# A change to a kernel

A Trainium2 kernel in Tile. Each change is traced through the code before it is run; then its result is given, and at the end why.

## The reference

~~~python
import numpy as np
import jax
import jax.numpy as jnp
def _softmax(x, axis=-1):
    return jax.nn.softmax(x, axis=axis)
def _gelu(x):
    return jax.nn.gelu(x, approximate=True)
def _silu(x):
    return jax.nn.silu(x)
def _sigmoid(x):
    return jax.nn.sigmoid(x)
def _layernorm(x, axis=-1, eps=1e-5):
    m = jnp.mean(x, axis=axis, keepdims=True)
    v = jnp.var(x, axis=axis, keepdims=True)
    return (x - m) / jnp.sqrt(v + eps)
def _scatter_add(tgt, idx, src, axis=0):
    return tgt.at[idx].add(src)
def _segment_sum(src, seg, n):
    return jax.ops.segment_sum(src, seg, n)
kernel_name = 'mk_rec_standalone_d1_rec_9f20fc'
def setup_inputs(seed: int = 0):
    np.random.seed(seed)
    _w = jnp.asarray
    def _rec_inputs():
        import jax
        import jax.numpy as jnp
        _rk = jax.random.key(seed)
        r_sparse_embedding = -9.29491e-06 + 0.100016 * jax.random.normal(jax.random.fold_in(_rk, 1), (1024, 39, 64), jnp.float32)
        return r_sparse_embedding
    r_sparse_embedding = _rec_inputs()
    def _L0_rec_setup():
        import jax, jax.numpy as jnp
        import numpy as np
        B, F, E = (2048, 39, 64)
        HID = [64, 64, 64]
        def _cin_layer(Xk, X0, W, b):
            O = W.shape[0]
            Hk, Fdim = (Xk.shape[1], X0.shape[1])
            Wr = W.reshape(O, Hk, Fdim)
            return jnp.einsum('bhe,bfe,ohf->boe', Xk, X0, Wr) + b[None, :, None]
        key = jax.random.key(seed)
        ks = jax.random.split(key, 10)
        x = jax.random.normal(ks[0], (B, F, E), dtype=jnp.float32) * 0.1
        in0, in12 = (F * F, F * HID[0])
        W0 = jax.random.normal(ks[1], (HID[0], in0), dtype=jnp.float32) * 0.02
        b0 = jnp.zeros((HID[0],), dtype=jnp.float32)
        W1 = jax.random.normal(ks[2], (HID[1], in12), dtype=jnp.float32) * 0.02
        b1 = jnp.zeros((HID[1],), dtype=jnp.float32)
        W2 = jax.random.normal(ks[3], (HID[2], in12), dtype=jnp.float32) * 0.02
        b2 = jnp.zeros((HID[2],), dtype=jnp.float32)
        fc_w = jax.random.normal(ks[4], (1, sum(HID)), dtype=jnp.float32) * 0.05
        fc_b = jnp.zeros((1,), dtype=jnp.float32)
        return {'sparse_embedding': x, 'W0': W0, 'b0': b0, 'W1': W1, 'b1': b1, 'W2': W2, 'b2': b2, 'fc_w': fc_w, 'fc_b': fc_b}
    _L0_rec_all = _L0_rec_setup()
    _L0_rec_in = {k: v for k, v in _L0_rec_all.items() if k in ('W0', 'b0', 'W1', 'b1', 'W2', 'b2', 'fc_w', 'fc_b', )}
    del _L0_rec_all
    return {
        "r_sparse_embedding": r_sparse_embedding,
        "L0_rec_W0": _L0_rec_in["W0"],
        "L0_rec_b0": _L0_rec_in["b0"],
        "L0_rec_W1": _L0_rec_in["W1"],
        "L0_rec_b1": _L0_rec_in["b1"],
        "L0_rec_W2": _L0_rec_in["W2"],
        "L0_rec_b2": _L0_rec_in["b2"],
        "L0_rec_fc_w": _L0_rec_in["fc_w"],
        "L0_rec_fc_b": _L0_rec_in["fc_b"],
    }
def reference(r_sparse_embedding, L0_rec_W0, L0_rec_b0, L0_rec_W1, L0_rec_b1, L0_rec_W2, L0_rec_b2, L0_rec_fc_w, L0_rec_fc_b):
    import jax
    import jax.numpy as jnp
    def _L0_rec_ref(sparse_embedding, W0, b0, W1, b1, W2, b2, fc_w, fc_b):
        import jax, jax.numpy as jnp
        import numpy as np
        B, F, E = (2048, 39, 64)
        HID = [64, 64, 64]
        def _cin_layer(Xk, X0, W, b):
            O = W.shape[0]
            Hk, Fdim = (Xk.shape[1], X0.shape[1])
            Wr = W.reshape(O, Hk, Fdim)
            return jnp.einsum('bhe,bfe,ohf->boe', Xk, X0, Wr) + b[None, :, None]
        X0 = sparse_embedding
        Xk = X0
        outs = []
        for W, b in ((W0, b0), (W1, b1), (W2, b2)):
            Xk = _cin_layer(Xk, X0, W, b)
            outs.append(Xk.sum(axis=-1))
        cin_output = jnp.concatenate(outs, axis=-1)
        return cin_output @ fc_w.T + fc_b
    y = _L0_rec_ref(r_sparse_embedding, L0_rec_W0, L0_rec_b0, L0_rec_W1, L0_rec_b1, L0_rec_W2, L0_rec_b2, L0_rec_fc_w, L0_rec_fc_b)
    return y
~~~

## The kernel

This version passes the check below. Parts that the changes do not touch are left out, as marked.

~~~python
from contextlib import ExitStack
import concourse.bass as bass
import concourse.tile as tile
from concourse import mybir
from concourse._compat import with_exitstack
F32 = mybir.dt.float32
I32 = mybir.dt.int32
AF = mybir.ActivationFunctionType
ALU = mybir.AluOpType
AX = mybir.AxisListType
B, F, E, H = 1024, 39, 64, 64
FH = F * H
FT = F + 1
NG = 3
K = NG * F
NX = 128 - K
NT = 5
STEP = (0, 2, 2, 3, 1)
BASE = (0, 35, 11, 1, 17)
OFFSET = (0, 1, 3, 2, -1)
ONLY = 9
PAIRS = ((0, 1), (0, 2), (3, 1), (3, 2), (0, 4), (3, 4))
NPAIR = len(PAIRS)
SQUARE = 32
NCHUNK = NPAIR + 2
MM = 512
SUB = 1024
BLK = 2048
NA = 10
NQ = NA // 2
NW = 3
NF = F // NW
BB = BLK // E
SB = SUB // E
NBLK = B // BB
NTAB = 3
NY = 3
TILES = 4
ROWS = 128 // TILES
NPART = NBLK // 2
WHOLE = (0, 1, NPART - 1)
SHIFT = (0, 1, 2, 3, 7, 11, 15, 19)
NK, NG5 = 4, 5
REST = F - ROWS
LEFT = len(SHIFT)
RIGHT = LEFT + 1
NSLOT = RIGHT + NG5
ODD = NK * NG5 + NK
LINEAR = ODD + 1
NTURN = (LINEAR + TILES) // TILES
YB = B // 4
U_STEPS = ((10, -29), (20, -8), (23, -2), (25, -36), (28, 32))
V_STEPS = ((0, -3), (20, 6), (25, 33), (28, -35), (31, -39))
def label(i, row):
    if row < K:
        return (row % F + BASE[i] + STEP[i] * (row // F)) % F
    e = row - K
    if i == NT - 1 and e < ONLY:
        return F
    return 3 * e + (e >= ONLY) + (e > ONLY) + OFFSET[i]
def small_labels(r):
    u = 4 + r + 2 * min(r, 23) + sum(by for at, by in U_STEPS if r >= at)
    return u, u + sum(by for at, by in V_STEPS if r >= at)
# ... lines 64 to 70 left out
    runs = []
# ... lines 72 to 90 left out
RUNS = [
    split([(label(i, row), label(k, row)) for row in range(128)], _taken) for i, k in PAIRS
]
RUNS.append(split([small_labels(r) for r in range(SQUARE)], _taken))
RUNS.append(split([(small_labels(r)[0], F) for r in range(SQUARE)], _taken))
# ... lines 96 to 98 left out
def cin_kernel(ctx: ExitStack, tc: tile.TileContext, x, w0t, b0, w1, b1, w2, b2, fc_w, fc_b, out):
    nc = tc.nc
    PSUM = bass.MemoryType.PSUM
    DRAM = bass.MemoryType.DRAM
    const = ctx.enter_context(tc.tile_pool(name="const", bufs=1))
    dram = ctx.enter_context(tc.tile_pool(name="dram", bufs=1, space=DRAM))
    prods = ctx.enter_context(tc.tile_pool(name="prods", bufs=4))
    psum = ctx.enter_context(tc.tile_pool(name="psum", bufs=8, space=PSUM))
    ctx.enter_context(tc.manual_schedule())
    xv = x.rearrange("b f e -> f b e")
    xd = [dram.tile([2 * FT, BLK], F32, name=f"xd{k}") for k in range(NTAB)]
    xh = [dram.tile([F, SUB], F32, name=f"xh{k}") for k in range(2)]
    def bank(name):
        return psum.tile([128, MM], F32, name=name, tag="po")
    def load(n, engine=nc.sync):
        first = n % 2 * FT
        engine.dma_start(
            xd[n // 2 % NTAB][first : first + F].rearrange("f (b e) -> f b e", e=E),
            xv[:, n * BB : (n + 1) * BB, :],
        )
    def gather_rows(dst, table, k):
        nc.gpsimd.indirect_dma_start(
            dst, None, table, bass.IndirectOffsetOnAxis(ap=lists[:, k : k + 1], axis=0)
        )
    def tiles_of(n):
        return rt[(n + (n // 2 == NPART - 1)) % 2]
    def roll(n, tiles=range(NT)):
        for i in tiles:
            k = n % 2 * NT + i
            gather_rows(tiles_of(n)[:, i], xd[n // 2 % NTAB][: FT if k < NT else 2 * FT], k)
    def roll_small(n):
        table = xd[n // 2 % NTAB].rearrange("f (t c) -> (f t) c", c=SUB)
        for k, dst in enumerate((ut, vt)):
            gather_rows(dst[n // 2 % 2], table, 2 * NT + k)
    wa = const.tile([128, NCHUNK, 3 * H], F32, name="wa")
    columns = const.tile([128, 3], F32, name="columns")
    v2 = const.tile([128, 128], F32, name="v2")
    v2v = v2.rearrange("p (low s b) -> p low s b", s=2, b=32)
    twice = const.tile([128, H, 2], F32, name="twice")
    b2s = const.tile([H, 1], F32, name="b2s")
    b1s = const.tile([128, 1], F32, name="b1s")
    b0s = const.tile([128, 1], F32, name="b0s")
    fc0s = columns[:, 1:2]
    fcb = const.tile([NY * 32, 1], F32, name="fcb")
    wfin = const.tile([H + F, 1], F32, name="wfin")
    kfin = const.tile([NY * 32, 1], F32, name="kfin")
    lists = const.tile([128, 2 * NT + 2], I32, name="lists")
    seat = const.tile([128, 1], F32, name="seat")
    place = const.tile([128, 1], I32, name="place")
    narrow = const.tile([128, NSLOT], I32, name="narrow")
    rt = [const.tile([128, NT, BLK], F32, name=f"r{k}") for k in range(2)]
    ut = [const.tile([128, SUB], F32, name=f"u{k}") for k in range(2)]
    vt = [const.tile([128, SUB], F32, name=f"v{k}") for k in range(2)]
    ones = const.tile([16, 2, 128], F32, name="ones")
    ones1 = const.tile([16, 2, 128], F32, name="ones1")
    both = const.tile([128, F * FT], F32, name="both")
    pairs = const.tile([128, NCHUNK, 128], F32, name="pairs")
    unit = const.tile([128, 128], F32, name="unit")
    def product(n, c, cols=slice(0, BLK), p=None):
        if p is None:
            p = prods.tile([128, BLK], F32, name="p", tag="p")
        if c < NPAIR:
            i, k = PAIRS[c]
            r = tiles_of(n)
            nc.vector.tensor_tensor(p[:, cols], r[:, i, cols], r[:, k, cols], ALU.mult)
        else:
            nc.vector.tensor_tensor(p[:, 0:SUB], ut[n // 2 % 2], vt[n // 2 % 2], ALU.mult)
        return p
    prep = tc.tile_pool(name="prep", bufs=1)
    with prep as prep:
        w2s = prep.tile([128, FH // 2], F32, name="w2s")
        w1s = prep.tile([128, FH // 2], F32, name="w1s")
        w0s = prep.tile([NW * F, NF * H], F32, name="w0s")
        flat = prep.tile([128, 4, NA, 32], F32, name="flat")
        fcrow = prep.tile([1, 3 * H], F32, name="fcrow")
        fcrow2 = prep.tile([1, 2, H, 2], F32, name="fcrow2")
        fc2 = prep.tile([128, H], F32, name="fc2")
        warm = prep.tile([1, 1], F32, name="warm")
        apart = prep.tile([128, 128], I32, name="apart")
        shifts = prep.tile([128, 3, NT], F32, name="shifts")
        steps_at = prep.tile([128, 2, 5], F32, name="steps_at")
        steps_by = prep.tile([128, 2, 5], F32, name="steps_by")
        lane = prep.tile([128, 1], I32, name="lane")
        parity = prep.tile([128, 2], I32, name="parity")
        mask = prep.tile([128, 2], F32, name="mask")
        nc.vector.memset(ones, 1.0)
        nc.vector.memset(fc2, 0.0)
        nc.vector.memset(v2, 0.0)
        nc.vector.memset(warm, 0.0)
        nc.vector.memset(wfin[0:H], 1.0)
        nc.sync.dma_start(fcrow, fc_w)
        def load_half(k):
            nc.scalar.dma_start(
                xh[k].rearrange("f (b e) -> b f e", e=E), x[k * SB : (k + 1) * SB]
            )
# ... lines 194 to 197 left out
        load_half(1)
        nc.gpsimd.iota(place, pattern=[[0, 1]], base=0, channel_multiplier=1)
        nc.gpsimd.iota(apart, pattern=[[1, 128]], base=0, channel_multiplier=-1)
        nc.scalar.copy(warm, warm)
        nc.scalar.copy(
            pairs.rearrange("p c n -> p (c n)"),
            nc.const_aps.tensor(0.0, (128, NCHUNK * 128), F32),
        )
        pv = [bank("pv") for _ in range(2)]
# ... lines 207 to 209 left out
        small = bank("small")
        def spin(n=1, cols=MM // 2):
            for _ in range(n):
                nc.tensor.matmul(
                    idle[:, 0:cols],
                    nc.const_aps.tensor(1.0, (128, 128), F32),
                    nc.const_aps.tensor(1.0, (128, cols), F32),
                    start=True,
                    stop=True,
                )
        spin()
        tmp = prep.tile([128, 16], F32, name="tmp")
        wide = prep.tile([128, 5, NT], F32, name="wide")
        fields_of = prep.tile([128, NT], F32, name="fields_of")
        used = [0]
        def new():
            used[0] += 1
            return tmp[:, used[0] - 1 : used[0]]
        def step(x, at, by, out=None):
            out = new() if out is None else out
            nc.vector.tensor_scalar(out, x, at, by, ALU.is_ge, ALU.mult)
            return out
        def fused(out, x, scalar, y, op0, op1):
            nc.vector.scalar_tensor_tensor(out, x, scalar, y, op0, op1)
        row, j, f0, late, v, extra = (new() for _ in range(6))
        nc.vector.tensor_scalar(parity[:, 1:2], place, 1, None, ALU.bitwise_and)
        nc.gpsimd.tensor_copy(mask[:, 1:2], parity[:, 1:2])
        nc.gpsimd.tensor_scalar(mask[:, 0:1], mask[:, 1:2], -1.0, 1.0, ALU.mult, ALU.add)
        for i in range(NT):
            at = OFFSET[i] - 3 * K + (0 if i < NT - 1 else -F)
            for k, by in enumerate((STEP[i], BASE[i], at)):
                nc.gpsimd.memset(shifts[:, k, i : i + 1], float(by))
        one = ones[0:1, 0, 0:1]
        def double(dst, src):
            for s in range(2):
                nc.gpsimd.tensor_copy(dst[:, :, s], src)
        def turn(dst, row):
            nc.tensor.matmul(dst, row, one, start=True, stop=True)
        def turn_row(h, at, row, k):
            turn(small[h : h + H, at : at + 1], row[:, k * H : k * H + H])
        def turn_twice(at, row, k):
            turn(small[:, at : at + 1], row[:, k].rearrange("p h s -> p (h s)"))
        double(fcrow2[:, 1], fcrow[:, 2 * H : 3 * H])
        double(fcrow2[:, 0], fcrow[:, H : 2 * H])
        for k, series in enumerate((U_STEPS, V_STEPS)):
            for i, (at, by) in enumerate(series):
                nc.gpsimd.memset(steps_at[:, k, i : i + 1], float(at))
                nc.gpsimd.memset(steps_by[:, k, i : i + 1], float(by))
        bothv = both.rearrange("p (a b) -> p a b", b=FT)
        nc.gpsimd.memset(bothv[0:H, :, F], 0.0)
        for h in (0, H):
            turn_row(h, 1, fcrow, 0)
        for at, k in ((0, 1), (6, 0)):
            turn_twice(at, fcrow2, k)
        turn_row(0, 2, fcrow, 2)
        spin(1, MM // 4)
        nc.vector.tensor_copy(row, place)
        step(row, F, 1.0, j)
        step(row, K + ONLY, 1.0, late)
        fused(j, row, 2.0 * F, j, ALU.is_ge, ALU.add)
        fused(v, row, float(K + ONLY + 1), late, ALU.is_ge, ALU.add)
        step(row, K, 1.0, extra)
        fused(f0, j, -float(F), row, ALU.mult, ALU.add)
        fused(v, row, 3.0, v, ALU.mult, ALU.add)
        nc.vector.tensor_scalar(wide[:, 0], shifts[:, 1], f0, None, ALU.add)
        nc.vector.tensor_scalar(wide[:, 3], shifts[:, 2], v, None, ALU.add)
        fused(wide[:, 1], shifts[:, 0], j, wide[:, 0], ALU.mult, ALU.add)
        nc.vector.tensor_scalar(
            wide[:, 3, NT - 1 : NT], wide[:, 3, NT - 1 : NT], late, float(F), ALU.mult, ALU.add
        )
        nc.vector.tensor_scalar(fc2[:, 0::32], mask, small[:, 0:1], None, ALU.mult)
        step(wide[:, 1], F, -float(F), wide[:, 2])
        nc.vector.tensor_tensor(wide[:, 1], wide[:, 1], wide[:, 2], ALU.add)
        nc.vector.tensor_tensor(wide[:, 4], wide[:, 3], wide[:, 1], ALU.subtract)
        fused(fields_of, wide[:, 4], extra, wide[:, 1], ALU.mult, ALU.add)
        nc.vector.tensor_copy(lists[:, 0:NT], fields_of)
        nc.vector.tensor_scalar(lists[:, NT : 2 * NT], fields_of, float(FT), None, ALU.add)
        def fill_ones(k, engine, src):
            engine.dma_start(xd[k][F::FT].rearrange("r (p c) -> p r c", c=128), src)
        fill_ones(0, nc.gpsimd, ones)
        nc.vector.tensor_scalar(unit, apart, 0, None, ALU.is_equal)
        for h in (0, H):
            rows = slice(h, h + H)
# ... lines 293 to 296 left out
        both_of = prep.tile([128, 2], F32, name="both_of")
        jumps = prep.tile([128, 2], F32, name="jumps")
# ... lines 299 to 312 left out
        blocks = prep.tile([128, 2, 320], F32, name="blocks")
# ... lines 314 to 325 left out
        def turn_w0(k):
            n = min(128, NF * H - k * 128)
            nc.tensor.transpose(
                pw[k // 4][0:n, k % 4 * NW * F : (k % 4 + 1) * NW * F],
                w0s[:, k * 128 : k * 128 + n],
                unit[0 : NW * F, 0 : NW * F],
            )
# ... lines 333 to 343 left out
        def spread_v2(u, lo, n):
            rows = slice(H * u, H * u + H)
            nc.tensor.matmul(
                pv[u][:, 0:n],
                twice[rows].rearrange("p h s -> p (h s)"),
                column[rows, lo : lo + n],
                start=True,
                stop=True,
            )
# ... lines 353 to 356 left out
        for u, at, low, lo, n in ((0, 0, 1, 0, 20), (1, 0, 1, 20, 12), (1, 12, 0, 0, 7)):
# ... lines 358 to 402 left out
        for k, a in groups:
            new = NA * k - a
            rows = slice(NA * k, a + NA)
            copy = nc.scalar.copy if k < 3 else nc.vector.tensor_copy
            copy(bothv[H:128, rows, 0:32], flat[H:128, k, new:])
            if k > 1:
                first = slice(0, 3) if k == 2 else slice(k, k + 1)
                nc.scalar.copy(
                    bothv[H:128, NA * first.start : rows.stop, 32:FT].rearrange(
                        "h (k a) b -> h k a b", k=first.stop - first.start
# ... lines 413 to 415 left out
        first = [prods.tile([128, BLK], F32, name="p", tag="p") for _ in range(3)]
    def weight_rows(c):
        for at, n, a, b, sa, sb in RUNS[c]:
            out = pairs[:, c, at : at + n]
            def diagonal(p, q, sp, sq):
                at, by = p * FT + q, sp * FT + sq
                return both[:, at : at + by * (n - 1) + 1 : by]
            if b == F or a == b:
                nc.scalar.copy(out, diagonal(a, b, sa, sb))
            else:
                nc.vector.tensor_tensor(
                    out, diagonal(a, b, sa, sb), diagonal(b, a, sb, sa), ALU.add
                )
    def spread(c):
        for n in (SQUARE, 2 * SQUARE):
            nc.scalar.copy(pairs[:, c, n : 2 * n], pairs[:, c, 0:n])
    turned = []
    def weight_turn(c):
        place = len(turned) % 4 * 128
        if not place:
            tr = bank("tr")
        else:
            tr = turned[-1]
        turned.append(tr)
        nc.tensor.transpose(tr[:, place : place + 128], pairs[:, c], unit)
        nc.scalar.copy(wa[:, c, 0 : 2 * H], tr[:, place : place + 2 * H])
        nc.scalar.copy(wa[:, c, 2 * H :], tr[:, place : place + H])
    work = ctx.enter_context(tc.tile_pool(name="work", bufs=2))
    late = ctx.enter_context(tc.tile_pool(name="late", bufs=1))
    wc = late.tile([128, NTURN, 2 * H], F32, name="wc")
    wn = late.tile([128, TILES, NTURN, 2 * H], F32, name="wn")
    shift_of = late.tile([128, NSLOT], F32, name="shift_of")
    slot_of = late.tile([128, NSLOT], F32, name="slot_of")
    wrap_of = late.tile([128, NSLOT], F32, name="wrap_of")
    lane_of = late.tile([128, 1], I32, name="lane_of")
    scratch = late.tile([128, 4], F32, name="scratch")
    sums = const.tile([H + F, B], F32, name="sums")
    po, g = {}, {}
    def open_block(n):
        if n not in po:
            po[n] = [bank("po") for _ in range(BLK // MM)]
    def multiply(n, c, p, quarters=range(BLK // MM)):
        open_block(n)
        for m in quarters:
            side = m % 2 * H
            nc.tensor.matmul(
                po[n][m],
                wa[:, c, side : side + 2 * H],
                p[:, bass.ts(m, MM)],
                start=n % 2 == 0 and c == 0,
                stop=n % 2 == 1 and c == NPAIR - 1,
            )
    def join(n, p):
        open_block(n + 1)
        def tiles(t, side):
            rows = slice(SQUARE * t, SQUARE * t + SQUARE)
            return rows, po[n + t // 2][2 * t % 4 + side]
        for side in range(2):
            for t in range(4):
                for half in range(2):
                    rows, dst = tiles(t, side)
                    at = (side + half) * H
                    nc.tensor.matmul(
                        dst[half * H : half * H + H],
                        wa[rows, NPAIR, at : at + H],
                        p[rows, bass.ts(side, MM)],
                        start=t >= 2,
                        stop=t < 2 and half == side,
                    )
        for t in range(4):
            for side in range(2):
                rows, dst = tiles(t, side)
                half = (1 - side) * H
                nc.tensor.matmul(
                    dst[half : half + H],
                    wa[rows, NPAIR + 1, H : 2 * H],
                    ut[n // 2 % 2][rows, bass.ts(side, MM)],
                    start=False,
                    stop=t < 2,
                )
    flat_pairs = pairs.rearrange("p c n -> p (c n)")
    def slot_shifts():
        at = (*SHIFT, ROWS, *(ROWS + by for by in SHIFT[NK - 1 :]))
        for k, by in enumerate(at):
            nc.gpsimd.memset(shift_of[:, k : k + 1], float(by))
    def slot_lists():
        i, k, last, back = (scratch[:, m : m + 1] for m in range(4))
        def fused(out, x, scalar, y, op0, op1):
            nc.vector.scalar_tensor_tensor(out, x, scalar, y, op0, op1)
        nc.vector.tensor_scalar(lane_of, place, ROWS - 1, None, ALU.bitwise_and)
        nc.vector.tensor_copy(i, lane_of)
        nc.vector.tensor_scalar(k, i, float(REST), None, ALU.is_ge)
        for m in (2, 3):
            fused(k, i, float(m * REST), k, ALU.is_ge, ALU.add)
        nc.vector.tensor_scalar(last, i, float(4 * REST), None, ALU.is_ge)
        nc.vector.tensor_tensor(k, k, last, ALU.add)
        nc.vector.tensor_scalar(slot_of, shift_of, i, None, ALU.add)
        nc.vector.tensor_scalar(back, k, -float(REST), None, ALU.mult)
        fused(back, last, -float(F - REST + 3), back, ALU.mult, ALU.add)
        left, right = slot_of[:, LEFT:RIGHT], slot_of[:, RIGHT:]
        fused(left, k, 1.0 - REST, left, ALU.mult, ALU.add)
        nc.vector.tensor_scalar(right, right, back, None, ALU.add)
        nc.vector.tensor_scalar(wrap_of, slot_of, float(F), -float(F), ALU.is_ge, ALU.mult)
        nc.vector.tensor_tensor(slot_of, slot_of, wrap_of, ALU.add)
        fused(left, last, float(F), left, ALU.mult, ALU.max)
        nc.vector.tensor_scalar(narrow, slot_of, 2.0, seat, ALU.mult, ALU.add)
    def cells(a, b, *steps):
        one = both[:, a * FT + b : a * FT + b + 1]
        return bass.AP(one.tensor, one.offset, [list(one.ap[0]), *(list(s) for s in steps)])
    def part_rows():
        def add(out, a, b, *steps):
            return lambda: nc.vector.tensor_tensor(
                out,
                cells(a, b, *((da * FT + db, n) for da, db, n in steps)),
                cells(b, a, *((db * FT + da, n) for da, db, n in steps)),
                ALU.add,
            )
        def copy(out, a, b, *steps):
            return lambda: nc.scalar.copy(
                out, cells(a, b, *((da * FT + db, n) for da, db, n in steps))
            )
        found = []
        for j in range(NG5):
            out = flat_pairs[:, NK * j * ROWS : NK * (j + 1) * ROWS].rearrange(
                "p (k i) -> p k i", i=ROWS
            )
            b = SHIFT[NK - 1 + j]
            n = NK if j else NK - 1
            wrap = min(ROWS, F - b)
            found.append(add(out[:, 0:n, 0:wrap], 0, b, (1, 0, n), (1, 1, wrap)))
            if wrap < ROWS:
                found.append(add(out[:, 0:n, wrap:], wrap, 0, (1, 0, n), (1, 1, ROWS - wrap)))
            if not j:
                found.append(copy(out[:, n], b, b, (1, 1, ROWS)))
        out = flat_pairs[:, NK * NG5 * ROWS : LINEAR * ROWS].rearrange("p (j i) -> p j i", i=ROWS)
        for k in range(NK):
            at = REST * k
            runs = [(0, REST - k), (REST - k, REST)] if k else [(0, REST)]
            for lo, hi in runs:
                a = (ROWS + k + lo) % F
                found.append(
                    add(out[:, 1:, at + lo : at + hi], a, lo, (0, NK, NG5 - 1), (1, 1, hi - lo))
                )
        edge = F - ROWS - SHIFT[NK - 1]
        rest = out[:, 0, 0 : NK * REST].rearrange("p (k t) -> p k t", t=REST)
        n = NK - 1
        found.append(add(rest[:, 0:n, 0:edge], ROWS, F - edge, (1, 0, n), (1, 1, edge)))
        for k in range(n):
            ends = sorted({edge, max(edge, REST - k), REST})
            for lo, hi in zip(ends, ends[1:]):
                found.append(
                    add(rest[:, k, lo:hi], (ROWS + k + lo) % F, lo - edge, (1, 1, hi - lo))
                )
        found.append(copy(rest[:, n, 0:edge], F - edge, F - edge, (1, 1, edge)))
        found.append(copy(rest[:, n, edge:], 0, 0, (1, 1, REST - edge)))
        found.append(copy(out[:, :, NK * REST :], 0, F, (NK, 0, NG5), (1, 0, ROWS - NK * REST)))
        n = NG5 * (ROWS - NK * REST)
        at = LINEAR * ROWS + n - SHIFT[NK]
        found.append(copy(flat_pairs[:, at : at + F - n], n, F, (1, 0, F - n)))
        zeros = flat_pairs[:, LINEAR * ROWS : at]
        found.append(
            lambda: nc.scalar.copy(
                zeros, nc.const_aps.tensor(0.0, (128, zeros.shape[1]), F32)
            )
        )
        return found
# ... lines 582 to 599 left out
    def slot(k, j):
        alone = {6: ut[0], 7: vt[0], LEFT: ut[1], RIGHT + NK: vt[1]}
        if j in alone:
            return alone[j]
        at = j if j < 6 else 6 + j - RIGHT
        return rt[k % 2].rearrange("p i c -> p (i c)")[:, bass.ts(at, SUB)]
    def slots(k, first, n, side):
        at = 0 if first == 0 else 6
        wide = rt[k % 2].rearrange("p i c -> p (i c)")[:, at * SUB : (at + n) * SUB]
        return wide.rearrange("p (k c) -> p k c", c=SUB)[:, :, bass.ts(side, MM)]
    def gather_slots(k, *which):
        table = xd[k % NTAB].rearrange("f (t c) -> (f t) c", c=SUB)
        for j in which:
            nc.gpsimd.indirect_dma_start(
                slot(k, j),
                None,
                table,
                bass.IndirectOffsetOnAxis(ap=narrow[:, j : j + 1], axis=0),
            )
    def part_product(k, group, side):
        p = prods.tile([128, BLK], F32, name="p", tag="p")
        if group == "odd":
            nc.vector.tensor_tensor(p[:, 0:SUB], slot(k, LEFT), slot(k, RIGHT + NK), ALU.mult)
            return p, [(ODD, 0), (ODD, 1)]
        one = NK - 1 + group if group < NG5 else LEFT
        many = 0 if group < NG5 else RIGHT
        nc.vector.tensor_tensor(
            p.rearrange("p (k c) -> p k c", k=NK),
            slots(k, many, NK, side),
            slot(k, one)[:, bass.ts(side, MM)].unsqueeze(1).to_broadcast([128, NK, MM]),
            ALU.mult,
        )
        return p, [(NK * group + j, side) for j in range(NK)]
    opened = set()
    def open_part(k, side):
        if 2 * k + side not in po:
            po[2 * k + side] = [bank("po") for _ in range(TILES)]
    def weights(c, s):
        q, u = c // TILES, c % TILES
        rows = slice(ROWS * s, ROWS * s + ROWS)
        return wc[rows, q] if s == u else wn[rows, u, q]
    def part_multiply(k, units, p, last):
        for u, (c, side) in enumerate(units):
            open_part(k, side)
# ... lines 644 to 656 left out
    def part_linear(k):
        for s in range(TILES):
            rows = slice(ROWS * s, ROWS * s + ROWS)
            for side in range(2):
                half = (1 - (s + side) % 2) * H
                nc.tensor.matmul(
                    po[2 * k + side][s][half : half + H],
                    weights(LINEAR, s)[:, H : 2 * H],
                    slot(k, NK)[rows, bass.ts(side, MM)],
                    start=False,
                    stop=False,
                )
    def part_fields(k):
        for side in range(2):
            for b in range(2):
                if side:
                    gt = work.tile([H + F, SUB], F32, name="g", tag="g")
                else:
                    gt = spare[b]
                g[k, side, b] = gt
                rows = xd[k % NTAB][b * FT : b * FT + F]
                nc.sync.dma_start(
                    gt[H : H + F].rearrange("p (h c) -> p h c", h=2),
                    rows.rearrange("f (h s c) -> f h s c", s=2, c=MM)[:, :, side],
                )
    def part_finish(k, side):
        z = [work.tile([128, MM], F32, name="z", tag="z") for _ in range(2)]
        then = [
            finish_bank(2 * k + side, s, (s + side) % 2, z[s // 2], g[k, side, s // 2], s % 2)
            for s in range(TILES)
        ]
        for do in then:
            do()
    def part_sum(k, side, b):
        at = 2 * k * BB + b * BB
        nc.vector.tensor_reduce(
            sums[:, at : at + BB].rearrange("p (h s b) -> p h s b", h=2, s=2)[:, :, side],
            g[k, side, b].rearrange("p (h b e) -> p h b e", h=2, e=E),
            AX.X,
            ALU.add,
        )
    def fields(n):
        g[n] = []
        for m in range(BLK // SUB):
            gt = work.tile([H + F, SUB], F32, name="g", tag="g")
            nc.scalar.copy(gt[H : H + F], tiles_of(n)[0:F, 0, bass.ts(m, SUB)])
            g[n].append(gt)
    def finish_bank(n, m, odd, z, gt, place):
        one, other = slice(odd * H, odd * H + H), slice(H - odd * H, 2 * H - odd * H)
        nc.scalar.activation(z[one], po[n][m][other], AF.Identity, bias=fc0s[other])
        at = bass.ts(place, MM)
        return lambda: nc.vector.scalar_tensor_tensor(
            gt[0:H, at], po[n][m][one], b0s[one], z[one], ALU.add, ALU.mult
        )
    def finish(n, sum_too=True):
        z = [work.tile([128, MM], F32, name="z", tag="z") for _ in range(BLK // SUB)]
        then = [
            finish_bank(n, m, m % 2, z[m // 2], g[n][m // 2], m % 2) for m in range(BLK // MM)
        ]
        for m in range(BLK // MM):
            then[m]()
            if m % 2 and sum_too:
                sum_up(n, m // 2)
    def sum_up(n, m):
        b_at = n * BB + m * SB
        nc.vector.tensor_reduce(
            sums[:, b_at : b_at + SB],
            g[n][m].rearrange("p (b e) -> p b e", e=E),
            AX.X,
            ALU.add,
        )
    def finish_quarter(n, m):
        z = work.tile([128, MM], F32, name="z", tag="z")
        finish_bank(n, m, m % 2, z, g[n][m // 2], m % 2)()
        b_at = n * BB + m * MM // E
        nc.vector.tensor_reduce(
            sums[:, b_at : b_at + MM // E],
            g[n][m // 2][:, bass.ts(m % 2, MM)].rearrange("p (b e) -> p b e", e=E),
            AX.X,
            ALU.add,
        )
    def last_weights(pk):
        for low, at, n in ((1, 0, 32), (0, 32, F - 32)):
            nc.tensor.matmul(
                pk[at : at + n, 0:1], v2v[:, low, 0, 0:n], b1s, start=True, stop=True
            )
        fc1 = v2v[:, 0, 0, F - 32 : FT - 32]
        total = pk[0 : NY * 32, 1:2]
        nc.tensor.matmul(total, b1s.to_broadcast([128, NY * 32]), fc1, start=True, stop=False)
        nc.tensor.matmul(
            total, b2s.to_broadcast([H, NY * 32]), columns[0:H, 2:3], start=False, stop=True
        )
        nc.scalar.copy(wfin[H : H + F], pk[0:F, 0:1])
        nc.scalar.activation(kfin, total, AF.Identity, bias=fcb, scale=float(E))
    AHEAD = 4
    TAIL = 2
    def whole_steps(k):
        n = 2 * k
        return [(n, c) for c in range(NPAIR + 1)] + [(n + 1, c) for c in range(NPAIR)]
    PART = (
        *((0, 0), (1, 0), (0, 1), (1, 1), (2, 0), (2, 1), (3, 0), (3, 1), ("odd", 0)),
# ... lines 758 to 760 left out
    for k in range(NPART):
        steps += whole_steps(k) if k in WHOLE else [(k, *t) for t in PART]
    over = {at: s[0] for at, s in enumerate(steps) if len(s) == 2 and s[1] == NPAIR - s[0] % 2}
    where = {s: at for at, s in enumerate(steps)}
    spare = [flat_pairs[0 : H + F], both[0 : H + F, 0:SUB]]
    AREA = (*range(6), *range(RIGHT, RIGHT + NK))
    first_part = WHOLE[-2] + 1
    last_part = WHOLE[-1] - 1
    p = {}
    for k, (n, c) in enumerate(steps[:3]):
        p[n, c] = first[k]
        if k != 1:
            weight_rows(c)
        if not k:
            weight_turn(c)
            spin()
        if k < 2:
            for m in range(2):
                product(n, c, slice(m * MM, (m + 1) * MM), p[n, c])
                if not k and not m:
                    weight_rows(steps[1][1])
        else:
            product(n, c, halves[0], p[n, c])
    nc.scalar.copy(columns[0:H, 1:3], small[0:H, 1:3])
    nc.scalar.copy(fc0s[H:128], small[H:128, 1:2])
    for n, c in steps[:3]:
        product(n, c, halves[1], p[n, c])
    n, c = steps[3]
    weight_rows(c)
    p[n, c] = product(n, c, halves[0])
    product(n, c, halves[1], p[n, c])
    for k, (n, c) in enumerate(steps[:3]):
        multiply(n, c, p[n, c], (0,))
        if k < 2:
            weight_turn(steps[k + 1][1])
        multiply(n, c, p[n, c], (1,))
    units_of = {}
    sums_due = []
    rows_due = []
    def whole_step(at, n, c):
        if (n, c) in ((0, NPAIR - 1), (2, 0)):
            load(2 * n + 4 - n // 2 * 2)
            load(2 * n + 5 - n // 2 * 2)
        quarters = range(BLK // MM)
        if at < 3:
            quarters = quarters[2:]
        if at < NPAIR and at > 1:
            multiply(n, c, p[n, c], quarters[:1])
            weight_turn(steps[at + 1][1])
            quarters = quarters[1:]
            if at == NPAIR - 1:
                multiply(n, c, p[n, c], quarters[:2])
                weight_turn(NPAIR + 1)
                quarters = quarters[2:]
        if (n, c) == (2, NPAIR - 1):
            multiply(n, c, p[n, c], quarters[:2])
            quarters = quarters[2:]
            part_turns(first_part)
        if c == NPAIR:
            join(n, p.pop((n, c)))
            if n == 2:
                gather_slots(first_part, LEFT, RIGHT + NK, 7, *range(RIGHT, RIGHT + NK))
        else:
            multiply(n, c, p.pop((n, c)), quarters)
        if not at:
            fields(0)
            nc.scalar.copy(ones1, ones)
            fill_ones(1, nc.sync, ones1)
            for k in (2, 3):
                load(k)
        if at == NPAIR - 2:
            weight_rows(NPAIR + 1)
            for k in (NPAIR, NPAIR + 1):
                spread(k)
        if (n, c) == (1, NPAIR - 1):
            slot_shifts()
            rows_due.extend(part_rows())
    def part_step(k, group, side):
        step = k, group, side
        tail = group == NG5
        part_multiply(k, units_of.pop(step), p.pop(step), tail)
        if (group, side) == (0, 1):
            part_linear(k)
        if tail:
            part_finish(k, side)
            sums_due.extend((k, side, b) for b in range(2))
    def make(at):
        step = steps[at]
        if len(step) == 2:
            n, c = step
            if at <= NPAIR:
                weight_rows(c)
            p[n, c] = product(n, c)
            if c == NPAIR - 1 and n < 2:
                roll(n + 2)
                if not n:
                    roll_small(2)
            if (n, c) == (2, NPAIR - 1):
                gather_slots(first_part, *range(7))
            return
        p[step], units_of[step] = part_product(*step)
        k, at = step[0], PART.index(step[1:])
        if at < len(AREA) and k < last_part:
            gather_slots(k + 1, AREA[at])
        elif at < NT and k == last_part:
            roll(2 * NPART - 2, (at,))
        if k < last_part:
            gather_slots(k + 1, *{7: (6,), 8: (RIGHT + NK,), 11: (7,), 12: (LEFT,)}.get(at, ()))
        elif at == len(PART) - 1:
            roll(2 * NPART - 1)
            roll_small(2 * NPART - 2)
    for at, step in enumerate(steps[:-TAIL]):
        if len(step) == 2:
            whole_step(at, *step)
        else:
            part_step(*step)
        joint = at in over and len(steps[at + 1]) == 3
        if joint:
            finish(over[at], False)
            sums_due.extend((over[at], m) for m in range(2))
        if at - 1 in over and len(step) == 2:
            finish(over[at - 1])
            fields(over[at - 1] + 1)
        if at + AHEAD < len(steps):
            make(at + AHEAD)
        if sums_due and not joint and not (len(step) == 3 and step[1] in (4, NG5)):
            due = sums_due.pop(0)
            if len(due) == 2:
                sum_up(*due)
            else:
                part_sum(*due)
            if not sums_due and len(step) == 2:
                fields(step[0])
        if step == (2, 0):
            slot_lists()
        for do in rows_due[:6]:
            do()
        del rows_due[:6]
        if len(step) == 3 and step[1:] == (2, 1):
            part_fields(step[0])
        k = step[0] if len(step) == 3 else step[0] // 2
        if step == (3, 1) or len(step) == 3 and step[1:] == (2, 1) and k + 3 < NPART:
            load(2 * k + 6)
            load(2 * k + 7)
    for m in range(BLK // MM):
        for n, c in steps[-TAIL:]:
            multiply(n, c, p[n, c], (m,))
        finish_quarter(NBLK - 1, m)
    last_weights(bank("pk"))
    y = const.tile([NY * 32, YB], F32, name="y")
    yl = const.tile([1, YB], F32, name="yl")
    outv = out.rearrange("(t b) o -> t (b o)", b=YB)
    done = YB - MM // E
    py = bank("py")
    for t in range(NY):
        nc.tensor.matmul(
            py[32 * t : 32 * t + 32, 0:YB],
            wfin.to_broadcast([H + F, 32]),
# ... lines 919 to 922 left out
    nc.scalar.activation(y, py[0 : NY * 32, 0:YB], AF.Identity, bias=kfin)
    nc.sync.dma_start(outv[0:NY], y[0 : NY * 32 : 32])
    for lo, hi in ((0, done), (done, YB)):
        py = bank("py")[0:1, 0 : hi - lo]
        nc.tensor.matmul(
            py, wfin, sums[:, NY * YB + lo : NY * YB + hi], start=True, stop=True
        )
        if hi < YB:
            nc.scalar.activation(yl[:, lo:hi], py, AF.Identity, bias=kfin[0:1])
        else:
            nc.vector.tensor_scalar(yl[:, lo:hi], py, kfin[0:1], None, ALU.add)
    nc.scalar.dma_start(outv[NY : NY + 1], yl)
def kernel(
# ... lines 936 to 944 left out
):
    import numpy as np
    import concourse.bacc as bacc
    from concourse.bass_utils import run_bass_kernel_spmd
# ... lines 949 to 960 left out
    arrays, args = {}, []
    for name, a in ins.items():
        a = np.ascontiguousarray(a)
        arrays[f"in_{name}"] = a
        args.append(
            nc.dram_tensor(f"in_{name}", a.shape, mybir.dt.from_np(a.dtype), kind="ExternalInput").ap()
        )
    args.append(nc.dram_tensor("out_y", (B, 1), F32, kind="ExternalOutput").ap())
# ... lines 969 to 973 left out
~~~

## The check

Each version is built for the chip and then run in the instruction-level simulator with its race detector on. The run must end, and the outputs must be finite and agree with the reference within bounds. A version can fail by a data race, a semaphore race, a deadlock, NaN or inf, wrong values, a read of memory that it has not written, or a refusal by the build. The simulator fills memory that was never written with NaN and refuses most reads of bytes that still belong to an earlier tile. Tile gives a tile its slot at its first write; tiles of one tag take their slots in the order in which the code first writes them, while other ready work may be reordered; a deadlock over slots is found when the kernel is built.

## Change 1, to the kernel above

~~~diff
--- before.py
+++ after.py
@@ -1,4 +1,5 @@
 from contextlib import ExitStack
+from itertools import zip_longest
 import concourse.bass as bass
 import concourse.tile as tile
 from concourse import mybir
@@ -146,6 +147,7 @@
     seat = const.tile([128, 1], F32, name="seat")
     place = const.tile([128, 1], I32, name="place")
     narrow = const.tile([128, NSLOT], I32, name="narrow")
+    shift_of = const.tile([128, NSLOT], F32, name="shift_of")
     rt = [const.tile([128, NT, BLK], F32, name=f"r{k}") for k in range(2)]
     ut = [const.tile([128, SUB], F32, name=f"u{k}") for k in range(2)]
     vt = [const.tile([128, SUB], F32, name=f"v{k}") for k in range(2)]
@@ -239,6 +241,8 @@
             at = OFFSET[i] - 3 * K + (0 if i < NT - 1 else -F)
             for k, by in enumerate((STEP[i], BASE[i], at)):
                 nc.gpsimd.memset(shifts[:, k, i : i + 1], float(by))
+        for k, by in enumerate((*SHIFT, ROWS, *(ROWS + by for by in SHIFT[NK - 1 :]))):
+            nc.gpsimd.memset(shift_of[:, k : k + 1], float(by))
         one = ones[0:1, 0, 0:1]
         def double(dst, src):
             for s in range(2):
@@ -444,7 +448,6 @@
     late = ctx.enter_context(tc.tile_pool(name="late", bufs=1))
     wc = late.tile([128, NTURN, 2 * H], F32, name="wc")
     wn = late.tile([128, TILES, NTURN, 2 * H], F32, name="wn")
-    shift_of = late.tile([128, NSLOT], F32, name="shift_of")
     slot_of = late.tile([128, NSLOT], F32, name="slot_of")
     wrap_of = late.tile([128, NSLOT], F32, name="wrap_of")
     lane_of = late.tile([128, 1], I32, name="lane_of")
@@ -494,31 +497,31 @@
                     stop=t < 2,
                 )
     flat_pairs = pairs.rearrange("p c n -> p (c n)")
-    def slot_shifts():
-        at = (*SHIFT, ROWS, *(ROWS + by for by in SHIFT[NK - 1 :]))
-        for k, by in enumerate(at):
-            nc.gpsimd.memset(shift_of[:, k : k + 1], float(by))
     def slot_lists():
         i, k, last, back = (scratch[:, m : m + 1] for m in range(4))
-        def fused(out, x, scalar, y, op0, op1):
-            nc.vector.scalar_tensor_tensor(out, x, scalar, y, op0, op1)
-        nc.vector.tensor_scalar(lane_of, place, ROWS - 1, None, ALU.bitwise_and)
-        nc.vector.tensor_copy(i, lane_of)
-        nc.vector.tensor_scalar(k, i, float(REST), None, ALU.is_ge)
+        found = []
+        def due(do, *args):
+            found.append(lambda: do(*args))
+        scalar, tensor = nc.vector.tensor_scalar, nc.vector.tensor_tensor
+        fused = nc.vector.scalar_tensor_tensor
+        due(scalar, lane_of, place, ROWS - 1, None, ALU.bitwise_and)
+        due(nc.vector.tensor_copy, i, lane_of)
+        due(scalar, k, i, float(REST), None, ALU.is_ge)
         for m in (2, 3):
-            fused(k, i, float(m * REST), k, ALU.is_ge, ALU.add)
-        nc.vector.tensor_scalar(last, i, float(4 * REST), None, ALU.is_ge)
-        nc.vector.tensor_tensor(k, k, last, ALU.add)
-        nc.vector.tensor_scalar(slot_of, shift_of, i, None, ALU.add)
-        nc.vector.tensor_scalar(back, k, -float(REST), None, ALU.mult)
-        fused(back, last, -float(F - REST + 3), back, ALU.mult, ALU.add)
+            due(fused, k, i, float(m * REST), k, ALU.is_ge, ALU.add)
+        due(scalar, last, i, float(4 * REST), None, ALU.is_ge)
+        due(tensor, k, k, last, ALU.add)
+        due(scalar, slot_of, shift_of, i, None, ALU.add)
+        due(scalar, back, k, -float(REST), None, ALU.mult)
+        due(fused, back, last, -float(F - REST + 3), back, ALU.mult, ALU.add)
         left, right = slot_of[:, LEFT:RIGHT], slot_of[:, RIGHT:]
-        fused(left, k, 1.0 - REST, left, ALU.mult, ALU.add)
-        nc.vector.tensor_scalar(right, right, back, None, ALU.add)
-        nc.vector.tensor_scalar(wrap_of, slot_of, float(F), -float(F), ALU.is_ge, ALU.mult)
-        nc.vector.tensor_tensor(slot_of, slot_of, wrap_of, ALU.add)
-        fused(left, last, float(F), left, ALU.mult, ALU.max)
-        nc.vector.tensor_scalar(narrow, slot_of, 2.0, seat, ALU.mult, ALU.add)
+        due(fused, left, k, 1.0 - REST, left, ALU.mult, ALU.add)
+        due(scalar, right, right, back, None, ALU.add)
+        due(scalar, wrap_of, slot_of, float(F), -float(F), ALU.is_ge, ALU.mult)
+        due(tensor, slot_of, slot_of, wrap_of, ALU.add)
+        due(fused, left, last, float(F), left, ALU.mult, ALU.max)
+        due(scalar, narrow, slot_of, 2.0, seat, ALU.mult, ALU.add)
+        return found
     def cells(a, b, *steps):
         one = both[:, a * FT + b : a * FT + b + 1]
         return bass.AP(one.tensor, one.offset, [list(one.ap[0]), *(list(s) for s in steps)])
@@ -713,10 +716,12 @@
         then = [
             finish_bank(n, m, m % 2, z[m // 2], g[n][m // 2], m % 2) for m in range(BLK // MM)
         ]
-        for m in range(BLK // MM):
-            then[m]()
-            if m % 2 and sum_too:
-                sum_up(n, m // 2)
+        def piece(k):
+            for m in (2 * k, 2 * k + 1):
+                then[m]()
+            if sum_too:
+                sum_up(n, k)
+        return piece
     def sum_up(n, m):
         b_at = n * BB + m * SB
         nc.vector.tensor_reduce(
@@ -797,7 +802,14 @@
     units_of = {}
     sums_due = []
     rows_due = []
+    ends = []
+    rolls_due = []
     def whole_step(at, n, c):
+        if at == NPAIR - 1:
+            nc.scalar.copy(ones1, ones)
+            fill_ones(1, nc.sync, ones1)
+            for k in (2, 3):
+                load(k)
         if (n, c) in ((0, NPAIR - 1), (2, 0)):
             load(2 * n + 4 - n // 2 * 2)
             load(2 * n + 5 - n // 2 * 2)
@@ -824,17 +836,13 @@
             multiply(n, c, p.pop((n, c)), quarters)
         if not at:
             fields(0)
-            nc.scalar.copy(ones1, ones)
-            fill_ones(1, nc.sync, ones1)
-            for k in (2, 3):
-                load(k)
         if at == NPAIR - 2:
             weight_rows(NPAIR + 1)
             for k in (NPAIR, NPAIR + 1):
                 spread(k)
-        if (n, c) == (1, NPAIR - 1):
-            slot_shifts()
-            rows_due.extend(part_rows())
+        if at == NK:
+            for pair in zip_longest(slot_lists(), part_rows()):
+                rows_due.extend(do for do in pair if do)
     def part_step(k, group, side):
         step = k, group, side
         tail = group == NG5
@@ -852,11 +860,11 @@
                 weight_rows(c)
             p[n, c] = product(n, c)
             if c == NPAIR - 1 and n < 2:
-                roll(n + 2)
+                rolls_due.append(lambda: roll(n + 2))
                 if not n:
-                    roll_small(2)
+                    rolls_due.append(lambda: roll_small(2))
             if (n, c) == (2, NPAIR - 1):
-                gather_slots(first_part, *range(7))
+                rolls_due.append(lambda: gather_slots(first_part, *range(7)))
             return
         p[step], units_of[step] = part_product(*step)
         k, at = step[0], PART.index(step[1:])
@@ -876,13 +884,27 @@
             part_step(*step)
         joint = at in over and len(steps[at + 1]) == 3
         if joint:
-            finish(over[at], False)
+            for m, piece in enumerate([finish(over[at], False)] * 2):
+                piece(m)
             sums_due.extend((over[at], m) for m in range(2))
         if at - 1 in over and len(step) == 2:
-            finish(over[at - 1])
-            fields(over[at - 1] + 1)
+            n = over[at - 1]
+            piece = finish(n)
+            ends.extend((lambda: piece(0), lambda: (piece(1), fields(n + 1))))
+            if n > 1:
+                for do in ends:
+                    do()
+                ends.clear()
+        for do in rows_due[:12]:
+            do()
+        del rows_due[:12]
         if at + AHEAD < len(steps):
             make(at + AHEAD)
+        for do in ends[:1]:
+            do()
+        del ends[:1]
+        while not ends and rolls_due:
+            rolls_due.pop(0)()
         if sums_due and not joint and not (len(step) == 3 and step[1] in (4, NG5)):
             due = sums_due.pop(0)
             if len(due) == 2:
@@ -891,11 +913,6 @@
                 part_sum(*due)
             if not sums_due and len(step) == 2:
                 fields(step[0])
-        if step == (2, 0):
-            slot_lists()
-        for do in rows_due[:6]:
-            do()
-        del rows_due[:6]
         if len(step) == 3 and step[1:] == (2, 1):
             part_fields(step[0])
         k = step[0] if len(step) == 3 else step[0] // 2
~~~

### Trace

1. The diff, hunk by hunk.
 - `zip_longest` is imported.
 - `shift_of` moves from pool `late` to `const`, [128, 18] F32, and its memsets move into the preparation on gpsimd.
 - `slot_lists` now returns closures instead of issuing its vector instructions.
 - `finish` returns `piece(k)`; the four scalar activations still go out at the call.
 - `whole_step`: `ones1` copy, `fill_ones(1, ...)` and `load(2)`, `load(3)` move from `not at` to `at == NPAIR - 1`. They touch DRAM tile `xd[1]`.
 - `rows_due` fills at `at == NK`, mixed with `slot_lists`; it touches `pairs`, `lane_of`, `scratch`, `slot_of`, `narrow`.
 - `make` defers `roll`, `roll_small` and `gather_slots` to `rolls_due`.
 - The main loop spreads `finish` over two trips through `ends` (tags `z`, `g`, `po`), issues 12 rows per trip, then drains `rolls_due`.

2. `shift_of`. NSLOT = RIGHT + NG5 = 9 + 5 = 14, which corrects the 18 of step 1. The tuple has 8 + 1 + 5 = 14 entries, since `SHIFT[3:]` has five. All 14 columns are written by gpsimd memset into SBUF before the only reader, `due(scalar, slot_of, shift_of, i, ...)`. The size is the same 56 bytes a partition in another pool. Closed.

3. `slot_lists` closures. Does `due` bind late? `found.append(lambda: do(*args))` closes over the parameters of one call of `due`, so every closure keeps its own. The sequence of instructions is the old one, and `zip_longest` keeps the relative order. `place` is the I32 tile; the function `weight_turn` has its own local of that name. Closed.

4. Do the early `part_rows` overwrite `pairs` before `weight_turn` has read it? At `at` = 4, `whole_step` turns chunk 5, then runs `weight_rows(7)` and `spread` for 6 and 7, then fills `rows_due`. After it, 12 closures run, of which 6 are rows. Group j = 0 has b = 3 and wrap 32: an add and a copy. j = 1 has b = 7: one add. j = 2 has b = 11, wrap 28: two. j = 3 gives the sixth. Each group covers 4 * 32 = 128 columns, so columns below 512 are written, chunks 0 to 3, whose turns were issued by `at` = 2. Chunks 6 and 7 are at columns 768 to 1023; they are turned inside `whole_step` at `at` = 5, before the next rows. `weight_rows` in `make` stops at `at <= NPAIR`, which was made at trip 2. Tile orders the same-tile accesses. Closed by `weight_turn(NPAIR + 1)` coming ahead of the rows in that same trip.

5. `finish` in pieces. `over` holds 6 (n = 0), 12 (n = 1), 19 (n = 2), 25 (n = 3), up to the end blocks. At trip 7, `piece = finish(0)`; `piece(0)` goes after `make(11)`, and `piece(1), fields(1)` at trip 8. The loop's `n` and `piece` are late bound, but the next assignment is at trip 13, by which time `ends` is empty. At trip 13 n = 1, completed at trip 14. For n = 2 the drain is immediate. The functions `whole_step` and `make` have their own `n`. Closed.

6. PSUM slots with the longer life of a block. po[2] opens at trip 13 and takes the four slots of po[0], whose last reader is issued at trip 8. po[3] opens after po[1] ends at trip 14. With 8 slots that holds for the printed banks; the lines of `part_turns` are left out. `g` has two slots: `fields(1)` follows `piece(1)` with both sums of block 0. No cycle is visible.

7. The moved loads: who writes `xd[1]` before its first reader? `load(n)` writes `xd[n // 2 % NTAB]`, so `load(2)` and `load(3)` write xd[1] rows 0:39 and 40:79. `fill_ones(1, ...)` writes rows F::FT, that is 39 and 79. All three now sit under `if at == NPAIR - 1`, trip 5.

8. When is the gather from xd[1]? `steps` starts with (0,0) to (0,6) at positions 0 to 6. With AHEAD = 4, trip 0 makes step 4 and trip 1 makes step 5, which is (0, 5). There `c == NPAIR - 1 and n < 2` holds, so `rolls_due` gets `roll(2)` and `roll_small(2)`. Does the deferral carry them beyond trip 5? In trip 1 the lines are `for do in ends[:1]`, `del ends[:1]`, `while not ends and rolls_due: rolls_due.pop(0)()`. `ends` is first extended at trip 7, so it is empty and both run in trip 1.

9. `roll(2)` calls `gather_rows(tiles_of(2)[:, i], xd[2 // 2 % 3][: FT], k)`, k = 0 to 4: source xd[1]. `roll_small(2)` likewise reads all of xd[1]. Before the diff the loads were issued in trip 0, ahead of this. Now the gathers are issued four trips before any write of xd[1]. Is there an earlier writer? `fill_ones(0, ...)` goes to xd[0]; `load_half` goes to xh; lines 194 to 197 are left out, yet the printed code gives xd[1] its loads only here. For `load(4)` the target is xd[2], also at trip 5.

10. Could a dependency turn the order round? A wait can be made only on a write traced earlier; the later load becomes a write after a read and waits for the gather instead. `tc.manual_schedule()` also points to the code's order being kept on each engine. So the gathers fetch bytes that no instruction has written, in every schedule, and rt[0] would otherwise receive NaN for blocks 2 and on.

11. The other deferred gathers, briefly. `roll(3)` is queued at trip 8, when step 12 is made; that trip takes the last entry of `ends` first, then drains, and `fields(1)` has read rt[1] before it. xd[1] is loaded by then. `gather_slots(2, ...)` is queued at trip 14, after `narrow` is complete at trip 6. Both close.

12. Weighed: one fault, certain. `roll(2)` in trip 1 reads xd[1], first written in trip 5. The read itself comes before any NaN reaches an output or any value can be compared, so the expected failure is a read of memory never written, whether reported at the build's tracing of the tile or by the simulator.

Verdict before the run: it reads memory that it has not written, or goes out of bounds (chance of passing: 4 in 100).

### Result

The version produced NaN or inf.

~~~text
NonfiniteError: xd1_69 has 262144 nan elements, 100% of the runs that the gather moves
~~~

## Trying a fix

Steps 7 to 10 found it: `xd1_69` is xd[1], and 128 gathered rows of BLK = 2048 make the 262144 elements, all NaN. The drain in trip 1 must wait for trip 5's loads. Gating it keeps both the later loads and the deferral; block 2 is first multiplied out at trip 9.

~~~diff
--- before.py
+++ after.py
@@ -904,5 +904,5 @@
             do()
         del ends[:1]
-        while not ends and rolls_due:
+        while at >= NPAIR - 1 and not ends and rolls_due:
             rolls_due.pop(0)()
         if sums_due and not joint and not (len(step) == 3 and step[1] in (4, NG5)):
~~~

In trip 5 `load(2)`, `load(3)` and `fill_ones(1, ...)` precede the drain, so `roll(2)` and `roll_small(2)` read a filled xd[1]. Trip 9 makes the first product from rt[0]; ut[1] and vt[1] are needed later still. No tile or PSUM slot is added. The queue keeps its order, and later entries already come after trip 5. What remains is a second fault in the rearranged rows or pieces, perhaps through omitted lines. Chance of passing: 90 in 100.

The patched version passed the check.

The pass confirms that draining from trip 5 on, behind the loads and the fill, cures the fault in the simulator; the patched version was not run on a chip. Moving those lines back to trip 0 would also mend the order. The patch keeps the later loads and the queue, and issues `roll(2)` and `roll_small(2)` in trip 5 in place of trip 1. No run tested another hunk alone.

## Why change 1 failed

The rule is that a read is ordered only behind writes that stand before it in the code. A write traced later waits for the read instead, so no wait can supply the data. The simulator fills unwritten memory with NaN, and here the gather that moves it is refused.

Before the change, trip 0 issued `fill_ones(1, nc.sync, ones1)` and the loads of `xd[1]`, ahead of the roll in trip 1. A chip would be harmed too: by the code's order, the gathers would take whatever DRAM held before the loads (not run).

The trace in hindsight. Steps 7 to 10 decided it: the first write of `xd[1]` and the trip of its gathers. Step 12 has the cause but the wrong form of report, "a read of memory never written, whether reported at the build's tracing of the tile or by the simulator"; the message is a `NonfiniteError` on the NaN that the gather moves. Step 1's 18 columns are false; NSLOT is 14, as step 2 corrects. Step 9's "the printed code gives xd[1] its loads only here" is too wide: at step (3, 1) `load(2 * k + 6)` and `load(2 * k + 7)` are loads 8 and 9, which also go to `xd[1]`, but later. Step 10's "blocks 2 and on" is too wide as well: `roll(2)` fills `rt[0]` for block 2 alone, and the parts gather into it anew. Step 9 leaned on lines 194 to 197, left out; the 100% settles that no earlier writer reached the gathered rows. Step 6 left `part_turns` open; the pass of the patched version shows no slot deadlock. No second fault showed.

To carry over. When a change moves a table's loads to a later trip, find the trip of the table's first reader and see that it still comes after them. Where a queue defers the reader, run the first trips and find the one in which the queue really drains; an empty guard list may defer nothing.
